# A change to a kernel

A Trainium2 kernel in raw Bass. Each change is traced through the code before it is run; then its result is given, and at the end why.

## The inputs

From the reference program:

~~~python
kernel_name = 'mk_adaln_d1_jaxref_r8_1d7159'
~~~

The reference program's inputs, by name, type and shape:

~~~text
L0_attn_x: float32 [16, 256, 128]
L0_attn_Wq: float32 [128, 128]
L0_attn_Wk: float32 [128, 128]
L0_attn_Wv: float32 [128, 128]
L0_attn_Wo: float32 [128, 128]
L0_ffn_Wqkv: float32 [6, 128, 3072]
L0_ffn_q_scale: float32 [6, 64]
L0_ffn_k_scale: float32 [6, 64]
L0_ffn_Wo: float32 [6, 1024, 128]
L0_ffn_ln_g: float32 [6, 128]
L0_ffn_ln_b: float32 [6, 128]
L0_ffn_W1: float32 [6, 128, 682]
L0_ffn_b1: float32 [6, 682]
L0_ffn_W2: float32 [6, 341, 128]
L0_ffn_b2: float32 [6, 128]
L0_c: float32 [16, 128]
L0_wmod: float32 [128, 768]
~~~

## The kernel

This version passes the check below. Parts that the changes do not touch are left out, as marked.

~~~python
from contextlib import ExitStack
import numpy as np
import concourse.bass as bass
from concourse import mybir
F32 = mybir.dt.float32
BF16 = mybir.dt.bfloat16
ACT = mybir.ActivationFunctionType
ALU = mybir.AluOpType
AX = mybir.AxisListType
P = 128
D = 128
B, S = 16, 256
TPB = S // P
NT = B * TPB
DEPTH = 6
H, DH = 16, 64
INNER = H * DH
PAIRS = H // 2
WIN = 32
WIDE = WIN + P
F = 341
FCH = [(0, 128), (128, 128), (256, 85)]
HPC = 8
CH = HPC * DH
KQ = 4
AT = NT + 1
YT = NT + 2
OT = 2 * NT + 1
FT = 4
NF = NT // FT
MASKED = -1.0e30
EPS = 1e-5
RMS_SCALE = float(D) ** -0.5
POOL_SETUP = 9
QK_SCALE = 8.0
ATT1_SCALE = float(D) ** -0.5
CR = 2
CHUNK_COL = [INNER, 0, INNER + CH, CH, 2 * INNER, 2 * INNER + CH]
def build(nc, a_x, a_wq, a_wk, a_wv, a_wo, f_wqkv, f_qs, f_ks, f_wo, f_g, f_b, f_w1, f_b1, f_w2, f_b2,
          c_in, wmod, ident_in, masks_in, center_in, rope_in, out):
    with ExitStack() as ctx:
        def sb(name, shape, dt=F32):
            return ctx.enter_context(nc.sbuf_tensor(name, shape, dt))
        def sem(name):
            return ctx.enter_context(nc.semaphore(name))
        bank = [ctx.enter_context(nc.psum_tensor(f"bank{i}", [P, 512], F32)) for i in range(8)]
# ... lines 47 to 53 left out
        neg_half = sb("neg_half", [P, HPC])
# ... lines 55 to 111 left out
        rc = sb("rc", [P, 2, CH])
        rs = sb("rs", [P, 2, CH])
        rsum = sb("rsum", [P, 2, CH])
        rot = sb("rot", [P, CH])
        n2 = sb("n2", [P, KQ, HPC])
        n2g = sb("n2g", [P, KQ, HPC])
        rn = sb("rn", [P, 2, KQ, HPC])
# ... lines 119 to 125 left out
        psm = sb("psm", [P, 2, 2])
        pinv = sb("pinv", [P, 2, 2])
# ... lines 128 to 148 left out
        chunk_done, sq_done, prod_done, red_done = (sem(n) for n in ("chunk_done", "sq_done", "prod_done", "red_done"))
        rsum_done, guard_done, rn_done, rot_done = (sem(n) for n in ("rsum_done", "guard_done", "rn_done", "rot_done"))
        rot_turned, t_copied, v_done = (sem(n) for n in ("rot_turned", "t_copied", "v_done"))
        ktail_done, vtail_done = sem("ktail_done"), sem("vtail_done")
        sims_done, max_done, shift_done, exp_done, inv_done, norm_done = (
            sem(n) for n in ("sims_done", "max_done", "shift_done", "exp_done", "inv_done", "norm_done"))
# ... lines 155 to 163 left out
        G = [bank[0], bank[1]]
        T = bank[2]
        SIM = [bank[3], bank[4]]
        PT = bank[5]
        O = bank[6]
        Z = bank[7]
        FH = [(bank[5], bank[6]), (bank[0], bank[1])]
        FT_B, FYC, FHT, FZ = bank[2], bank[3], bank[4], bank[7]
        N_CONST, N_ATTN, N_FFN = 12, 4, 7
        DA, AA, PA, GA = 26, 12, 7, 4
        def settle(eng):
            eng.wait_ge(pool_setup, POOL_SETUP)
        block = ctx.enter_context(nc.Block())
        @block.sync
        def _(sp):
# ... lines 179 to 187 left out
            with sp.Fori(0, DEPTH) as L:
# ... lines 189 to 203 left out
                with sp.Fori(0, B) as j:
                    sp.wait_ge(v_done, (L * AT + j * 2) * 2 + (2 + CR))
                    sp.wait_ge(pv_done, (L * NT + j * 2) * PAIRS + CR)
                    sp.dma_start(vt[:], v[P - WIN:P, 0, :]).then_inc(vtail_done, 16)
            for i in range(4):
                part = slice(i * NT // 4, (i + 1) * NT // 4)
                sp.wait_ge(gated, i + 1)
                sp.dma_start(o_dram[:, part, :], x[:, 1 + i * NT // 4:1 + (i + 1) * NT // 4, :]).then_inc(out_done, 16)
            sp.wait_ge(out_done, 64)
        @block.gpsimd
        def _(pool):
            for s in (xs_ready, rsum_done, guard_done, rn_done, rot_done, f_var, f_rstd, f_hm):
                pool.sem_inc(s, CR)
            nc.gpsimd.memset(neg_half[:], -0.5).then_inc(pool_setup, 1)
            nc.gpsimd.memset(eps[:], EPS).then_inc(pool_setup, 1)
            nc.gpsimd.memset(x[:, 0, :], 0.0).then_inc(pool_setup, 1)
            nc.gpsimd.memset(x[:, NT + 1:, :], 0.0).then_inc(pool_setup, 1)
            nc.gpsimd.memset(oT[:], 0.0).then_inc(pool_setup, 1)
            nc.gpsimd.memset(yTf[:, :, :, 0:1], 0.0).then_inc(pool_setup, 1)
            nc.gpsimd.memset(yT[:, :, 0:1], 0.0).then_inc(pool_setup, 1)
            pool.wait_ge(pool_setup, POOL_SETUP - 2)
            nc.gpsimd.memset(qT[0:DH, :, 1], 0.0).then_inc(pool_setup, 1)
            pool.wait_ge(pool_setup, POOL_SETUP - 1)
            nc.gpsimd.memset(qT[DH:P, :, 0], 0.0).then_inc(pool_setup, 1)
            pool.wait_ge(pool_setup, POOL_SETUP)
            with pool.Fori(0, B) as b:
                for half in range(2):
                    pool.wait_ge(m_act, b * AA + (3, AA)[half])
                    nc.gpsimd.tensor_tensor(var1[:], ssq[:], eps[:, 0:TPB], ALU.add).then_inc(m_pool, 1)
                    pool.wait_ge(m_pool, b * GA + (2 * half + 1))
                    nc.gpsimd.tensor_tensor(rstd[:], var1[:], neg_half[:, 0:TPB], ALU.pow).then_inc(m_pool, 1)
            def load_x(tile):
                nc.gpsimd.tensor_copy(xs[:], x[:, tile, :].rearrange("p a d -> p (a d)")).then_inc(xs_ready, 1)
            def rotate(a, following, par):
                for c in range(KQ):
                    n = a * KQ + c
                    slot = c % 2
                    pool.wait_ge(prod_done, n + (1 + CR))
                    if slot:
                        pool.wait_ge(rot_turned, n + (CR - 1))
                    nc.gpsimd.tensor_tensor(rsum[:, slot, :], rc[:, slot, :], rs[:, slot, :], ALU.add).then_inc(rsum_done, 1)
                    if c == 0:
                        load_x(following)
                    settle(pool)
                    pool.wait_ge(red_done, n + (1 + CR))
                    nc.gpsimd.tensor_scalar(n2g[:, c, :], n2[:, c, :], 1e-24, None, ALU.max).then_inc(guard_done, 1)
                    pool.wait_ge(guard_done, n + (1 + CR))
                    nc.gpsimd.tensor_tensor(rn[:, par, c, :], n2g[:, c, :], neg_half[:], ALU.pow).then_inc(rn_done, 1)
                    if slot == 0:
                        pool.wait_ge(rn_done, n + (1 + CR))
                        pool.wait_ge(rot_turned, n + (CR - 1))
                        nc.gpsimd.tensor_tensor(
                            rot[:].rearrange("p (h d) -> p h d", d=DH),
                            rsum[:, slot, :].rearrange("p (h d) -> p h d", d=DH),
                            rn[:, par, c, :, None].to_broadcast([P, HPC, DH]), ALU.mult).then_inc(rot_done, 1)
            with pool.Fori(0, DEPTH) as L:
                pool.wait_ge(attn_w_in, (L + 1) * (16 * N_ATTN))
                pool.wait_ge(x_full, (L + 1) * B)
                for i in range(4):
                    s = scales[:, i // 2, :].rearrange("p (x d) -> p x d", x=2)
                    if i % 2:
                        s = s[:, ::-1, :]
                    for t in range(TPB):
                        nc.gpsimd.tensor_tensor(
                            tables[:, i, t, :].rearrange("p (x d) -> p x d", x=2),
                            rope[:, i, t, :].rearrange("p (x d) -> p x d", x=2), s, ALU.mult).then_inc(tables_done, 1)
                load_x(bass.ds(1, 1))
                rotate(L * AT, bass.ds(2, 1), 0)
# ... lines 272 to 274 left out
                def rstd_ffn(k, slot):
                    pool.wait_ge(f_ss, k * FT + (FT + CR))
                    nc.gpsimd.tensor_tensor(vaf[:], ssf[:], eps[:, 0:FT], ALU.add).then_inc(f_var, 1)
                    pool.wait_ge(f_var, k + (1 + CR))
                    nc.gpsimd.tensor_tensor(rsf[:, slot, :], vaf[:], neg_half[:, 0:FT], ALU.pow).then_inc(f_rstd, 1)
                rstd_ffn(L * (NF + 1), 0)
                with pool.Fori(0, NF // 2) as f:
                    for slot in range(2):
                        k = L * (NF + 1) + f * 2 + slot
                        m = (L * NF + f * 2 + slot) * FT
                        for i in range(FT):
                            pool.wait_ge(f_gelu, m + (i + 1 + CR))
                            pool.wait_ge(f_hT, m + (i - 1 + CR))
                            nc.gpsimd.tensor_tensor(hm[:, i % 2, :], ha[:, i % 2, :], gg[:, i % 2, :], ALU.mult).then_inc(f_hm, 1)
                            if i == 1:
                                rstd_ffn(k + 1, 1 - slot)
        @block.scalar
        def _(act):
# ... lines 293 to 318 left out
                act.wait_ge(m_dve, b * DA + 24)
                nc.scalar.activation(sqj[:, 0, :], xc[:, 0, :], ACT.Square, scale=RMS_SCALE, accum_out=ssq[:, 0:1]).then_inc(m_act, 1)
                nc.scalar.activation(sqj[:, 1, :], xc[:, 1, :], ACT.Square, scale=RMS_SCALE, accum_out=ssq[:, 1:2]).then_inc(m_act, 1)
            def exps(g, s, N, par):
                act.wait_ge(shift_done, g + (s + 1 + CR))
                act.wait_ge(pt_done, g + (s - 1 + CR))
                slot = s % 2
                for h in range(2):
                    c, col = (1 if s < 4 else 3), (2 * s + h) % HPC
                    last = nc.scalar.activation(pr[:, slot, h, 0:N], SIM[slot][:, h * N:(h + 1) * N], ACT.Exp,
                                                scale=rn[:, par, c, col:col + 1], bias=shift[:, slot, h:h + 1],
                                                accum_out=psm[:, slot, h:h + 1])
                last.then_inc(exp_done, 1)
            def pt_copy(g, s, par):
                act.wait_ge(pt_done, g + (s + 1 + CR))
                act.wait_ge(pv_done, g + (s - 1 + CR))
                n = 2 * P + (2 * WIN if par else 0)
                nc.scalar.activation(pT[:, s % 2, 0:n], PT[:, 0:n], ACT.Copy).then_inc(pt_copied, 1)
            def o_copy(pairs, u, w, half):
                act.wait_ge(pv_done, pairs + CR)
                act.wait_ge(wo_done, w + ((0 if half else 1) + CR))
                nc.scalar.activation(oT[:, 4 * half:4 * half + 4, :], O[:].rearrange("p (c t) -> p c t", c=4),
                                     ACT.Copy).then_inc(o_copied, 1)
            def y_copy(y, par):
                if par:
                    act.wait_ge(xT_done, y + (1 + CR))
                    act.wait_ge(yT_ready, y + CR)
                    nc.scalar.activation(yT[64:P, 1, 0:1], yT[64:P, 0, P:P + 1], ACT.Copy)
                else:
                    act.wait_ge(xT_done, y + (1 + CR))
                nc.scalar.activation(yT[0:64, par, 0:P], T[0:64, 0:P], ACT.Copy)
                nc.scalar.activation(yT[64:P, par, 1:P + 1], T[64:P, 0:P], ACT.Copy).then_inc(yT_ready, 1)
            def square(a, c):
                act.wait_ge(chunk_done, a * 6 + (c + 1 + CR))
                act.wait_ge(red_done, a * KQ + (c - 1 + CR))
                nc.scalar.activation(sq[:, c % 2, :], G[c % 2][:], ACT.Square).then_inc(sq_done, 1)
            def t_copy(a, c, par):
                act.wait_ge(rot_turned, a * KQ + (c + 1 + CR))
                half = slice(4 * (c // 2), 4 * (c // 2) + 4)
                src = T[:].rearrange("p (c t) -> p c t", c=4)
                if c % 2:
                    nc.scalar.activation(qT[0:DH, par, 0, half, :], src[0:DH], ACT.Copy)
                    nc.scalar.activation(qT[DH:P, par, 1, half, :], src[DH:P], ACT.Copy).then_inc(t_copied, 1)
                    return
                if par:
                    dst = kTo[:, half, WIN:WIDE]
                else:
                    dst = kTe[:, half, :]
                nc.scalar.activation(dst, src, ACT.Copy).then_inc(t_copied, 1)
            def v_copy(a, c, par):
                act.wait_ge(chunk_done, a * 6 + (KQ + c + 1 + CR))
                nc.scalar.activation(v[:, par, c * CH:(c + 1) * CH], G[c % 2][:], ACT.Copy).then_inc(v_done, 1)
            def tile(b, a, y, w, u, par, batch):
                g = b * PAIRS
                N = WIDE if par else P
                nxt = 1 - par
                exps(g, 0, N, par)
                for s in range(PAIRS):
                    if s + 1 < PAIRS:
                        exps(g, s + 1, N, par)
                    pt_copy(g, s, par)
                    if s == 0:
                        o_copy(g, u, w, 1)
                        t_copy(a - 1, 3, par)
                        square(a, 0)
                    if s == 1:
                        square(a, 1)
                    if s == 2:
                        y_copy(y + 1, par)
                    if s == 3:
                        if nxt:
                            act.wait_ge(sims_done, g + (5 + CR))
                            nc.scalar.activation(kTo[:, :, 0:WIN], kTe[:, :, P - WIN:P], ACT.Copy).then_inc(ktail_done, 1)
                        square(a, 2)
                    if s == 4:
                        square(a, 3)
                        t_copy(a, 0, nxt)
                    if s == 5:
                        o_copy(g + 4, u + 1, w, 0)
                        t_copy(a, 1, nxt)
                    if s == 6:
                        if not nxt:
                            act.wait_ge(vtail_done, batch * 16 + 16)
                        v_copy(a, 0, nxt)
                    if s == 7:
                        t_copy(a, 2, nxt)
                v_copy(a, 1, nxt)
            with act.Fori(0, DEPTH) as L:
                y_copy(L * YT, 0)
                for c in range(KQ):
# ... lines 409 to 412 left out
                    t_copy(L * AT, c, 0)
                y_copy(L * YT + 1, 1)
                t_copy(L * AT, 2, 0)
                with act.Fori(0, B) as j:
                    for par in range(2):
                        t = j * 2 + par
                        tile(L * NT + t, L * AT + t + 1, L * YT + t + 1, L * (NT + 1) + t, L * OT + t * 2, par, L * B + j)
                t_copy(L * AT + NT, 3, 0)
                o_copy((L + 1) * (NT * PAIRS), (L + 1) * OT - 1, L * (NT + 1) + NT, 1)
                act.wait_ge(w1c_mm, L + (1 + CR))
                nc.scalar.activation(w1c[:, 0:F], bank[0][:, 0:F], ACT.Copy)
                nc.scalar.activation(w1c[:, F:2 * F], bank[1][:, 0:F], ACT.Copy).then_inc(w1c_done, 1)
                def front(k, slot):
                    act.wait_ge(f_xT, k + (1 + CR))
                    turned = FT_B[:].rearrange("p (b t) -> p b t", b=FT // TPB)
                    nc.scalar.activation(yTf[0:64, slot, :, 0:S], turned[0:64], ACT.Copy)
                    nc.scalar.activation(yTf[64:P, slot, :, 1:S + 1], turned[64:P], ACT.Copy).then_inc(f_yT, 1)
                def squares(k):
                    act.wait_ge(f_yc, k + (1 + CR))
                    for i in range(FT):
                        nc.scalar.activation(sqf[:, i, :], FYC[:, i * P:(i + 1) * P], ACT.Square, scale=RMS_SCALE,
                                             accum_out=ssf[:, i:i + 1]).then_inc(f_ss, 1)
# ... lines 435 to 453 left out
        def _(dve):
# ... lines 455 to 470 left out
            with dve.Fori(0, B) as b:
# ... lines 472 to 474 left out
                def centred(first, src):
                    nc.vector.tensor_reduce(tsum[:], src, AX.X, ALU.add).then_inc(m_dve, 1)
                    dve.wait_ge(m_dve, at + first)
                    nc.vector.tensor_scalar(nmean[:], tsum[:], -1.0 / D, None, ALU.mult).then_inc(m_dve, 1)
                    dve.wait_ge(m_dve, at + (first + 1))
                    nc.vector.tensor_tensor(xc[:], src, nmean[:, :, None].to_broadcast([P, TPB, D]),
                                            ALU.add).then_inc(m_dve, 1)
# ... lines 482 to 499 left out
                dve.wait_ge(m_dve, at + 11)
                nc.vector.tensor_tensor(h1s[:], h1[:], mod[:, 0:1, :].to_broadcast([P, TPB, D]), ALU.add).then_inc(m_dve, 1)
                dve.wait_ge(m_pe, b * PA + 3)
                nc.vector.tensor_copy(v1[:], bank[5][:, 0:S].rearrange("p (t d) -> p t d", t=TPB)).then_inc(m_dve, 1)
                dve.wait_ge(m_pe, b * PA + 4)
                nc.vector.tensor_reduce(nm1[:, 0:1], bank[6][:, 0:P], AX.X, ALU.max, negate=True).then_inc(m_dve, 1)
                nc.vector.tensor_reduce(nm1[:, 1:2], bank[6][:, P:P + S], AX.X, ALU.max, negate=True).then_inc(m_dve, 1)
                dve.wait_ge(m_dve, at + 15)
                nc.vector.tensor_scalar(nms1[:], nm1[:], ATT1_SCALE, None, ALU.mult).then_inc(m_dve, 1)
                dve.wait_ge(m_act, b * AA + 8)
                nc.vector.reciprocal(rin1[:], sum1[:]).then_inc(m_dve, 1)
                dve.wait_ge(m_dve, at + 17)
                nc.vector.tensor_scalar(p1[:, 0:P], p1[:, 0:P], rin1[:, 0:1], None, ALU.mult).then_inc(m_dve, 1)
                nc.vector.tensor_scalar(p1[:, P:P + S], p1[:, P:P + S], rin1[:, 1:2], None, ALU.mult).then_inc(m_dve, 1)
                dve.wait_ge(m_pe, b * PA + 7)
                nc.vector.tensor_tensor(att1[:], bank[1][:, 0:S].rearrange("p (t d) -> p t d", t=TPB),
                                        ga[:, None, :].to_broadcast([P, TPB, D]), ALU.mult).then_inc(m_dve, 1)
                dve.wait_ge(m_dve, at + 20)
                nc.vector.tensor_tensor(xn[:], x1[:, tiles, :], att1[:], ALU.add).then_inc(m_dve, 1)
                dve.wait_ge(m_dve, at + 21)
                centred(22, xn[:])
                nc.vector.tensor_copy(x1[:, tiles, :], xn[:])
                dve.wait_ge(m_pool, b * GA + 4)
                for t in range(TPB):
                    nc.vector.scalar_tensor_tensor(out=h1[:, t, :], in0=xc[:, t, :], scalar=rstd[:, t:t + 1], in1=mod[:, 4, :],
                                                   op0=ALU.mult, op1=ALU.mult).then_inc(m_dve, 1)
                dve.wait_ge(m_dve, at + 26)
                nc.vector.tensor_tensor(x[:, stream, :], h1[:], mod[:, 3:4, :].to_broadcast([P, TPB, D]), ALU.add).then_inc(x_full, 1)
            def products(a, c, par):
                dve.wait_ge(sq_done, a * KQ + (c + 1 + CR))
                dve.wait_ge(rsum_done, a * KQ + (c - 1 + CR))
                slot, which = c % 2, 2 * (c % 2)
                nc.vector.tensor_tensor(rc[:, slot, :].rearrange("p (h d) -> p h d", d=DH),
                                        G[slot][:].rearrange("p (h d) -> p h d", d=DH),
                                        tables[:, which, par:par + 1, :].to_broadcast([P, HPC, DH]), ALU.mult)
                nc.vector.tensor_tensor(
                    rs[:, slot, :].rearrange("p (h x d) -> p h x d", x=2, d=DH // 2),
                    G[slot][:].rearrange("p (h x d) -> p h x d", x=2, d=DH // 2)[:, :, ::-1, :],
                    tables[:, which + 1, par:par + 1, :].to_broadcast([P, HPC, DH]).rearrange("p h (x d) -> p h x d", x=2),
                    ALU.mult).then_inc(prod_done, 1)
            def norms(a, c):
                dve.wait_ge(sq_done, a * KQ + (c + 1 + CR))
                nc.vector.tensor_reduce(n2[:, c, :], sq[:, c % 2, :].rearrange("p (h d) -> p h d", d=DH), AX.X,
                                        ALU.add).then_inc(red_done, 1)
            def maxima(g, s, N):
                dve.wait_ge(sims_done, g + (s + 1 + CR))
                nc.vector.tensor_reduce(nmax[:, s % 2, :], SIM[s % 2][:, 0:2 * N].rearrange("p (h n) -> p h n", h=2), AX.X,
                                        ALU.max, negate=True).then_inc(max_done, 1)
            def shifts(g, a, s, par):
                dve.wait_ge(max_done, g + (s + 1 + CR))
                if s % 4 == 0:
                    dve.wait_ge(rn_done, a * KQ + ((4 if s else 2) + CR))
                c, col = (1 if s < 4 else 3), (2 * s) % HPC
                nc.vector.tensor_tensor(shift[:, s % 2, :], nmax[:, s % 2, :], rn[:, par, c, col:col + 2],
                                        ALU.mult).then_inc(shift_done, 1)
            def normalise(g, s, N):
                slot = s % 2
                dve.wait_ge(exp_done, g + (s + 1 + CR))
                nc.vector.reciprocal(pinv[:, slot, :], psm[:, slot, :]).then_inc(inv_done, 1)
                dve.wait_ge(inv_done, g + (s + 1 + CR))
                for h in range(2):
                    last = nc.vector.tensor_scalar(pr[:, slot, h, 0:N], pr[:, slot, h, 0:N], pinv[:, slot, h:h + 1], None, ALU.mult)
                last.then_inc(norm_done, 1)
            def update(w, at):
                dve.wait_ge(wo_done, w + (1 + CR))
                xt = x[:, at, :].rearrange("p a d -> p (a d)")
                nc.vector.tensor_tensor(xt, Z[:, 0:D], xt, ALU.add).then_inc(x_upd, 1)
            def tile(b, a, w, par, at):
                g = b * PAIRS
                N = WIDE if par else P
                nxt = 1 - par
                for s in range(2):
                    maxima(g, s, N)
                    shifts(g, a - 1, s, par)
                normalise(g, 0, N)
                chunk_of = {1: 0, 2: 1, 4: 2, 5: 3}
                for s in range(PAIRS):
                    if s + 2 < PAIRS:
                        maxima(g, s + 2, N)
                    if s in chunk_of:
                        products(a, chunk_of[s], nxt)
                    if s + 2 < PAIRS:
                        shifts(g, a - 1, s + 2, par)
                    if s + 1 < PAIRS:
                        normalise(g, s + 1, N)
                    if s in chunk_of:
                        norms(a, chunk_of[s])
                    if s == 3:
                        update(w, at)
            with dve.Fori(0, DEPTH) as L:
                dve.wait_ge(tables_done, L * 8 + 8)
                for c in range(KQ):
                    products(L * AT, c, 0)
                    norms(L * AT, c)
                with dve.Fori(0, B) as j:
                    for par in range(2):
                        t = j * 2 + par
                        tile(L * NT + t, L * AT + t + 1, L * (NT + 1) + t, par, bass.ds(t, 1))
                update(L * (NT + 1) + NT, bass.ds(NT, 1))
                dve.wait_ge(ffn_w_in, (L + 1) * (16 * N_FFN))
                nc.vector.tensor_scalar(w1g[:], w1[:], lng[:, 0:1], None, ALU.mult)
                nc.vector.tensor_copy(lnb_l[:], lnb[:, 0:1].to_broadcast([P, P])).then_inc(w1g_done, 1)
                dve.wait_ge(x_upd, (L + 1) * (NT + 1) + CR)
                dve.wait_ge(bias_mm, L + (1 + CR))
                nc.vector.tensor_tensor(bias1[:, 0:F], bank[5][:, 0:F], b1r[:, 0:F], ALU.add)
                nc.vector.tensor_tensor(bias1[:, F:2 * F], bank[6][:, 0:F], b1r[:, F:2 * F], ALU.add).then_inc(bias_done, 1)
                def front(k, slot, at):
                    nc.vector.tensor_tensor(xbf[:, slot], x[:, at, :], b2r[:, None, :].to_broadcast([P, FT, D]), ALU.add)
                    nc.vector.tensor_copy(xsf[:], x[:, at, :]).then_inc(f_xs, 1)
                front(L * (NF + 1), 0, bass.ds(1, FT))
                with dve.Fori(0, NF // 2) as f:
                    for slot in range(2):
# ... lines 612 to 617 left out
                        for i in range(FT):
# ... lines 619 to 623 left out
                            nc.vector.scalar_tensor_tensor(out=ha[:, i % 2, :], in0=ba[:, 0:F], scalar=rsf[:, slot, i:i + 1],
                                                           in1=bias1[:, 0:F], op0=ALU.mult, op1=ALU.add).then_inc(f_hb, 1)
                        dve.wait_ge(f_z, r + (1 + CR))
                        dve.wait_ge(f_xs, k + (1 + CR))
# ... lines 628 to 640 left out
        def _(pe):
# ... lines 642 to 682 left out
            def x_turn(y):
                pe.wait_ge(xs_ready, y + (1 + CR))
                nc.tensor.transpose(T[:, 0:P], xs[:], ident[:]).then_inc(xT_done, 1)
            def chunk(a, y, c, par):
                if c == 0:
                    pe.wait_ge(yT_ready, y + (1 + CR))
                if c < 2:
                    pe.wait_ge(v_done, a * 2 + (c - 1 + CR))
                else:
                    pe.wait_ge(prod_done, a * KQ + (c - 1 + CR))
                mm(G[c % 2][:], yT[:, par, 0:P], wqkv[:, CHUNK_COL[c]:CHUNK_COL[c] + CH],
                   start=True, stop=True).then_inc(chunk_done, 1)
            def turn(a, c):
                if c % 2:
                    pe.wait_ge(rsum_done, a * KQ + (c + 1 + CR))
                    src = rsum[:, 1, :]
                else:
                    pe.wait_ge(rot_done, a * 2 + (c // 2 + 1 + CR))
                    src = rot[:]
                for i in range(4):
                    last = nc.tensor.transpose(T[:, i * P:(i + 1) * P], src[:, i * P:(i + 1) * P], ident[:])
                last.then_inc(rot_turned, 1)
            def sims(g, a, s, par, batch):
                if s == 0:
                    pe.wait_ge(t_copied, a * KQ + (2 + CR))
                    if par:
                        pe.wait_ge(ktail_done, batch + (1 + CR))
                if s == 4:
                    pe.wait_ge(t_copied, a * KQ + (4 + CR))
                pe.wait_ge(exp_done, g + (s - 1 + CR))
                N = WIDE if par else P
                kT, mask = (kTo, mask_odd) if par else (kTe, mask_even)
                bk = SIM[s % 2]
                mm(bk[:, 0:2 * N].rearrange("p (h n) -> p h n", h=2), identb[:], mask[:, None, :].to_broadcast([P, 2, N]),
                   start=True, stop=False, skip_group_check=True)
                for h in range(2):
                    last = mm(bk[:, h * N:(h + 1) * N], qT[:, par, h, s, :], kT[:, s, :], start=False, stop=(h == 1),
                              skip_group_check=True)
                last.then_inc(sims_done, 1)
            def p_turn(g, s, par):
                pe.wait_ge(norm_done, g + (s + 1 + CR))
                pe.wait_ge(pt_copied, g + (s + CR))
                slot = s % 2
                own = WIN if par else 0
                for h in range(2):
                    last = nc.tensor.transpose(PT[:, h * P:(h + 1) * P], pr[:, slot, h, own:own + P], ident[:])
                if par:
                    for h in range(2):
                        last = nc.tensor.transpose(PT[0:WIN, 2 * P + h * WIN:2 * P + (h + 1) * WIN], pr[0:WIN, slot, h, 0:WIN],
                                                   ident[0:WIN, 0:WIN])
                last.then_inc(pt_done, 1)
            def outputs(g, a, u, s, par, batch):
                pe.wait_ge(pt_copied, g + (s + 1 + CR))
                if s == 0:
                    pe.wait_ge(v_done, a * 2 + (1 + CR))
                    if par:
                        pe.wait_ge(vtail_done, batch * 16 + 16)
                if s == 4:
                    pe.wait_ge(v_done, a * 2 + (2 + CR))
# ... lines 742 to 753 left out
            def project(u, w):
                pe.wait_ge(o_copied, u + (1 + CR))
                pe.wait_ge(x_upd, w + CR)
                for c in range(PAIRS):
                    last = mm(Z[:, 0:D], oT[:, c, :], wo[:, c, :], start=(c == 0), stop=(c == PAIRS - 1))
                last.then_inc(wo_done, 1)
            def tile(b, a, y, w, u, par, batch):
                g = b * PAIRS
                nxt = 1 - par
                chunk_of = {0: 0, 1: 1, 3: 2, 4: 3, 6: 4, 7: 5}
                sims(g, a - 1, 0, par, batch)
                sims(g, a - 1, 1, par, batch)
                for s in range(PAIRS):
                    if s + 2 < PAIRS:
                        sims(g, a - 1, s + 2, par, batch)
                    if s in chunk_of:
                        chunk(a, y, chunk_of[s], nxt)
                    p_turn(g, s, par)
                    if s == 0:
                        pe.wait_ge(t_copied, a * KQ + (CR - 1))
                        turn(a - 1, 3)
                    if s == 2:
                        pe.wait_ge(t_copied, a * KQ + CR)
                        x_turn(y + 1)
                    if s == 4:
                        pe.wait_ge(yT_ready, y + (2 + CR))
                        turn(a, 0)
                    if s == 5:
                        pe.wait_ge(t_copied, a * KQ + (1 + CR))
                        turn(a, 1)
                    if s == 7:
                        pe.wait_ge(t_copied, a * KQ + (2 + CR))
                        turn(a, 2)
                    if s >= 1:
                        outputs(g, a - 1, u, s - 1, par, batch)
                    if s == 2:
                        project(u, w)
                outputs(g, a - 1, u, PAIRS - 1, par, batch)
            with pe.Fori(0, DEPTH) as L:
# ... lines 793 to 797 left out
                turn(L * AT, 0)
                pe.wait_ge(t_copied, L * (AT * KQ) + (1 + CR))
                turn(L * AT, 1)
                pe.wait_ge(t_copied, L * (AT * KQ) + (2 + CR))
                x_turn(L * YT + 1)
                pe.wait_ge(yT_ready, L * YT + (2 + CR))
                turn(L * AT, 2)
                with pe.Fori(0, B) as j:
                    for par in range(2):
                        t = j * 2 + par
                        tile(L * NT + t, L * AT + t + 1, L * YT + t + 1, L * (NT + 1) + t, L * OT + t * 2, par, L * B + j)
                pe.wait_ge(t_copied, (L + 1) * (AT * KQ) + (CR - 1))
                turn(L * AT + NT, 3)
                project((L + 1) * OT - 1, L * (NT + 1) + NT)
                pe.wait_ge(x_upd, (L + 1) * (NT + 1) + CR)
                pe.wait_ge(v_done, (L + 1) * (2 * AT) + CR)
                pe.wait_ge(t_copied, (L + 1) * (KQ * AT) + CR)
                pe.wait_ge(w1g_done, L + (1 + CR))
                for i in range(2):
# ... lines 817 to 823 left out
                def x_turns(k):
                    pe.wait_ge(f_xs, k + (1 + CR))
                    for i in range(FT):
                        last = nc.tensor.transpose(FT_B[:, i * P:(i + 1) * P], xsf[:, i, :], ident[:])
                    last.then_inc(f_xT, 1)
                def centred_rows(k, slot):
                    pe.wait_ge(f_yT, k + (1 + CR))
                    pe.wait_ge(f_ss, k * FT + CR)
                    for i in range(FT):
                        last = mm(FYC[:, i * P:(i + 1) * P], yTf[:, slot, i // TPB, (i % TPB) * P:(i % TPB + 1) * P], center[:],
                                  start=True, stop=True)
                    last.then_inc(f_yc, 1)
                def hidden(m, slot, i):
                    pe.wait_ge(f_hb, m + (i - 1 + CR))
                    for half in (1, 0):
                        last = mm(FH[i % 2][half][:, 0:F], yTf[:, slot, i // TPB, (i % TPB) * P:(i % TPB + 1) * P],
                                  w1c[:, half * F:(half + 1) * F], start=True, stop=True)
                    last.then_inc(f_h, 1)
# ... lines 842 to 891 left out
_INS = ['L0_attn_x', 'L0_attn_Wq', 'L0_attn_Wk', 'L0_attn_Wv', 'L0_attn_Wo', 'L0_ffn_Wqkv', 'L0_ffn_q_scale',
        'L0_ffn_k_scale', 'L0_ffn_Wo', 'L0_ffn_ln_g', 'L0_ffn_ln_b', 'L0_ffn_W1', 'L0_ffn_b1', 'L0_ffn_W2',
        'L0_ffn_b2', 'L0_c', 'L0_wmod']
def kernel(**inputs):
# ... lines 896 to 900 left out
    for name, a in named:
        arrays[f"in_{name}"] = a
        args.append(nc.dram_tensor(f"in_{name}", a.shape, mybir.dt.from_np(a.dtype), kind="ExternalInput").ap())
    args.append(nc.dram_tensor("out_0", (B, S, D), F32, kind="ExternalOutput").ap())
# ... lines 905 to 908 left out
~~~

## The check

Each version is built for the chip and then run in the instruction-level simulator with its race detector on. The run must end, and the outputs must be finite and agree with the reference within bounds. A version can fail by a data race, a semaphore race, a deadlock, NaN or inf, wrong values, a read of memory that it has not written, or a refusal by the build. The simulator fills memory that was never written with NaN and refuses most reads of bytes that still belong to an earlier tile.

## Change 1, to the kernel above

~~~diff
--- before.py
+++ after.py
@@ -25,6 +25,7 @@
 KQ = 4
 AT = NT + 1
 YT = NT + 2
+ST = NT * PAIRS + 2
 OT = 2 * NT + 1
 FT = 4
 NF = NT // FT
@@ -35,7 +36,7 @@
 QK_SCALE = 8.0
 ATT1_SCALE = float(D) ** -0.5
 CR = 2
-CHUNK_COL = [INNER, 0, INNER + CH, CH, 2 * INNER, 2 * INNER + CH]
+CHUNK_COL = [0, INNER, CH, INNER + CH, 2 * INNER, 2 * INNER + CH]
 def build(nc, a_x, a_wq, a_wk, a_wv, a_wo, f_wqkv, f_qs, f_ks, f_wo, f_g, f_b, f_w1, f_b1, f_w2, f_b2,
           c_in, wmod, ident_in, masks_in, center_in, rope_in, out):
     with ExitStack() as ctx:
@@ -234,28 +235,33 @@
                     nc.gpsimd.tensor_tensor(rstd[:], var1[:], neg_half[:, 0:TPB], ALU.pow).then_inc(m_pool, 1)
             def load_x(tile):
                 nc.gpsimd.tensor_copy(xs[:], x[:, tile, :].rearrange("p a d -> p (a d)")).then_inc(xs_ready, 1)
+            def rotary_sum(a, c):
+                n = a * KQ + c
+                pool.wait_ge(prod_done, n + (1 + CR))
+                if c % 2 == 0:
+                    pool.wait_ge(rot_turned, n + (CR - 1))
+                nc.gpsimd.tensor_tensor(rsum[:, c % 2, :], rc[:, c % 2, :], rs[:, c % 2, :], ALU.add).then_inc(rsum_done, 1)
+            def norm_factor(a, c, par):
+                settle(pool)
+                pool.wait_ge(red_done, a * KQ + (c + 1 + CR))
+                done = a * KQ + (c + (0 if c % 2 else 2) + CR)
+                nc.gpsimd.tensor_scalar(n2g[:, c, :], n2[:, c, :], 1e-24, None, ALU.max).then_inc(guard_done, 1)
+                pool.wait_ge(guard_done, done)
+                nc.gpsimd.tensor_tensor(rn[:, par, c, :], n2g[:, c, :], neg_half[:], ALU.pow).then_inc(rn_done, 1)
             def rotate(a, following, par):
-                for c in range(KQ):
-                    n = a * KQ + c
-                    slot = c % 2
-                    pool.wait_ge(prod_done, n + (1 + CR))
-                    if slot:
-                        pool.wait_ge(rot_turned, n + (CR - 1))
-                    nc.gpsimd.tensor_tensor(rsum[:, slot, :], rc[:, slot, :], rs[:, slot, :], ALU.add).then_inc(rsum_done, 1)
+                for c in (0, 2):
+                    rotary_sum(a, c)
                     if c == 0:
                         load_x(following)
-                    settle(pool)
-                    pool.wait_ge(red_done, n + (1 + CR))
-                    nc.gpsimd.tensor_scalar(n2g[:, c, :], n2[:, c, :], 1e-24, None, ALU.max).then_inc(guard_done, 1)
-                    pool.wait_ge(guard_done, n + (1 + CR))
-                    nc.gpsimd.tensor_tensor(rn[:, par, c, :], n2g[:, c, :], neg_half[:], ALU.pow).then_inc(rn_done, 1)
-                    if slot == 0:
-                        pool.wait_ge(rn_done, n + (1 + CR))
-                        pool.wait_ge(rot_turned, n + (CR - 1))
-                        nc.gpsimd.tensor_tensor(
-                            rot[:].rearrange("p (h d) -> p h d", d=DH),
-                            rsum[:, slot, :].rearrange("p (h d) -> p h d", d=DH),
-                            rn[:, par, c, :, None].to_broadcast([P, HPC, DH]), ALU.mult).then_inc(rot_done, 1)
+                    rotary_sum(a, c + 1)
+                    norm_factor(a, c + 1, par)
+                    pool.wait_ge(rn_done, a * KQ + (c + 1 + CR))
+                    pool.wait_ge(rot_turned, a * KQ + (c + CR))
+                    nc.gpsimd.tensor_tensor(
+                        rot[:].rearrange("p (h d) -> p h d", d=DH),
+                        rsum[:, 1, :].rearrange("p (h d) -> p h d", d=DH),
+                        rn[:, par, c + 1, :, None].to_broadcast([P, HPC, DH]), ALU.mult).then_inc(rot_done, 1)
+                    norm_factor(a, c, par)
             with pool.Fori(0, DEPTH) as L:
                 pool.wait_ge(attn_w_in, (L + 1) * (16 * N_ATTN))
                 pool.wait_ge(x_full, (L + 1) * B)
@@ -319,12 +325,13 @@
                 act.wait_ge(m_dve, b * DA + 24)
                 nc.scalar.activation(sqj[:, 0, :], xc[:, 0, :], ACT.Square, scale=RMS_SCALE, accum_out=ssq[:, 0:1]).then_inc(m_act, 1)
                 nc.scalar.activation(sqj[:, 1, :], xc[:, 1, :], ACT.Square, scale=RMS_SCALE, accum_out=ssq[:, 1:2]).then_inc(m_act, 1)
-            def exps(g, s, N, par):
-                act.wait_ge(shift_done, g + (s + 1 + CR))
+            def exps(e, g, s, par):
+                N = WIDE if par else P
+                act.wait_ge(shift_done, e + (s + 1 + CR))
                 act.wait_ge(pt_done, g + (s - 1 + CR))
                 slot = s % 2
                 for h in range(2):
-                    c, col = (1 if s < 4 else 3), (2 * s + h) % HPC
+                    c, col = (0 if s < 4 else 2), (2 * s + h) % HPC
                     last = nc.scalar.activation(pr[:, slot, h, 0:N], SIM[slot][:, h * N:(h + 1) * N], ACT.Exp,
                                                 scale=rn[:, par, c, col:col + 1], bias=shift[:, slot, h:h + 1],
                                                 accum_out=psm[:, slot, h:h + 1])
@@ -356,7 +363,7 @@
                 act.wait_ge(rot_turned, a * KQ + (c + 1 + CR))
                 half = slice(4 * (c // 2), 4 * (c // 2) + 4)
                 src = T[:].rearrange("p (c t) -> p c t", c=4)
-                if c % 2:
+                if c % 2 == 0:
                     nc.scalar.activation(qT[0:DH, par, 0, half, :], src[0:DH], ACT.Copy)
                     nc.scalar.activation(qT[DH:P, par, 1, half, :], src[DH:P], ACT.Copy).then_inc(t_copied, 1)
                     return
@@ -368,33 +375,34 @@
             def v_copy(a, c, par):
                 act.wait_ge(chunk_done, a * 6 + (KQ + c + 1 + CR))
                 nc.scalar.activation(v[:, par, c * CH:(c + 1) * CH], G[c % 2][:], ACT.Copy).then_inc(v_done, 1)
-            def tile(b, a, y, w, u, par, batch):
+            def tile(e, b, a, y, w, u, par, batch):
                 g = b * PAIRS
-                N = WIDE if par else P
                 nxt = 1 - par
-                exps(g, 0, N, par)
                 for s in range(PAIRS):
                     if s + 1 < PAIRS:
-                        exps(g, s + 1, N, par)
+                        exps(e, g, s + 1, par)
+                    else:
+                        exps(e + PAIRS, g + PAIRS, 0, nxt)
+                    if s == 0:
+                        o_copy(g, u, w, 1)
+                    if s == 5:
+                        o_copy(g + 4, u + 1, w, 0)
                     pt_copy(g, s, par)
                     if s == 0:
-                        o_copy(g, u, w, 1)
+                        square(a, 0)
                         t_copy(a - 1, 3, par)
-                        square(a, 0)
                     if s == 1:
                         square(a, 1)
-                    if s == 2:
+                    if s == 3:
                         y_copy(y + 1, par)
-                    if s == 3:
                         if nxt:
-                            act.wait_ge(sims_done, g + (5 + CR))
+                            act.wait_ge(sims_done, e + (5 + CR))
                             nc.scalar.activation(kTo[:, :, 0:WIN], kTe[:, :, P - WIN:P], ACT.Copy).then_inc(ktail_done, 1)
                         square(a, 2)
                     if s == 4:
                         square(a, 3)
                         t_copy(a, 0, nxt)
                     if s == 5:
-                        o_copy(g + 4, u + 1, w, 0)
                         t_copy(a, 1, nxt)
                     if s == 6:
                         if not nxt:
@@ -402,7 +410,7 @@
                         v_copy(a, 0, nxt)
                     if s == 7:
                         t_copy(a, 2, nxt)
-                v_copy(a, 1, nxt)
+                        v_copy(a, 1, nxt)
             with act.Fori(0, DEPTH) as L:
                 y_copy(L * YT, 0)
                 for c in range(KQ):
@@ -413,10 +421,12 @@
                     t_copy(L * AT, c, 0)
                 y_copy(L * YT + 1, 1)
                 t_copy(L * AT, 2, 0)
+                exps(L * ST, L * (NT * PAIRS), 0, 0)
                 with act.Fori(0, B) as j:
                     for par in range(2):
                         t = j * 2 + par
-                        tile(L * NT + t, L * AT + t + 1, L * YT + t + 1, L * (NT + 1) + t, L * OT + t * 2, par, L * B + j)
+                        tile(L * ST + t * PAIRS, L * NT + t, L * AT + t + 1, L * YT + t + 1, L * (NT + 1) + t, L * OT + t * 2, par, L * B + j)
+                exps(L * ST + NT * PAIRS, (L + 1) * (NT * PAIRS), 1, 0)
                 t_copy(L * AT + NT, 3, 0)
                 o_copy((L + 1) * (NT * PAIRS), (L + 1) * OT - 1, L * (NT + 1) + NT, 1)
                 act.wait_ge(w1c_mm, L + (1 + CR))
@@ -528,7 +538,7 @@
             def products(a, c, par):
                 dve.wait_ge(sq_done, a * KQ + (c + 1 + CR))
                 dve.wait_ge(rsum_done, a * KQ + (c - 1 + CR))
-                slot, which = c % 2, 2 * (c % 2)
+                slot, which = c % 2, 2 - 2 * (c % 2)
                 nc.vector.tensor_tensor(rc[:, slot, :].rearrange("p (h d) -> p h d", d=DH),
                                         G[slot][:].rearrange("p (h d) -> p h d", d=DH),
                                         tables[:, which, par:par + 1, :].to_broadcast([P, HPC, DH]), ALU.mult)
@@ -541,22 +551,25 @@
                 dve.wait_ge(sq_done, a * KQ + (c + 1 + CR))
                 nc.vector.tensor_reduce(n2[:, c, :], sq[:, c % 2, :].rearrange("p (h d) -> p h d", d=DH), AX.X,
                                         ALU.add).then_inc(red_done, 1)
-            def maxima(g, s, N):
-                dve.wait_ge(sims_done, g + (s + 1 + CR))
+            def maxima(e, s, par):
+                N = WIDE if par else P
+                dve.wait_ge(sims_done, e + (s + 1 + CR))
                 nc.vector.tensor_reduce(nmax[:, s % 2, :], SIM[s % 2][:, 0:2 * N].rearrange("p (h n) -> p h n", h=2), AX.X,
                                         ALU.max, negate=True).then_inc(max_done, 1)
-            def shifts(g, a, s, par):
-                dve.wait_ge(max_done, g + (s + 1 + CR))
+            def shifts(e, a, s, par):
+                dve.wait_ge(max_done, e + (s + 1 + CR))
                 if s % 4 == 0:
                     dve.wait_ge(rn_done, a * KQ + ((4 if s else 2) + CR))
-                c, col = (1 if s < 4 else 3), (2 * s) % HPC
+                c, col = (0 if s < 4 else 2), (2 * s) % HPC
                 nc.vector.tensor_tensor(shift[:, s % 2, :], nmax[:, s % 2, :], rn[:, par, c, col:col + 2],
                                         ALU.mult).then_inc(shift_done, 1)
-            def normalise(g, s, N):
+            def inverses(e, s):
+                dve.wait_ge(exp_done, e + (s + 1 + CR))
+                nc.vector.reciprocal(pinv[:, s % 2, :], psm[:, s % 2, :]).then_inc(inv_done, 1)
+            def normalise(e, s, par):
+                N = WIDE if par else P
                 slot = s % 2
-                dve.wait_ge(exp_done, g + (s + 1 + CR))
-                nc.vector.reciprocal(pinv[:, slot, :], psm[:, slot, :]).then_inc(inv_done, 1)
-                dve.wait_ge(inv_done, g + (s + 1 + CR))
+                dve.wait_ge(inv_done, e + (s + 1 + CR))
                 for h in range(2):
                     last = nc.vector.tensor_scalar(pr[:, slot, h, 0:N], pr[:, slot, h, 0:N], pinv[:, slot, h:h + 1], None, ALU.mult)
                 last.then_inc(norm_done, 1)
@@ -564,37 +577,38 @@
                 dve.wait_ge(wo_done, w + (1 + CR))
                 xt = x[:, at, :].rearrange("p a d -> p (a d)")
                 nc.vector.tensor_tensor(xt, Z[:, 0:D], xt, ALU.add).then_inc(x_upd, 1)
-            def tile(b, a, w, par, at):
-                g = b * PAIRS
-                N = WIDE if par else P
+            def tile(e, a, w, par, at):
                 nxt = 1 - par
-                for s in range(2):
-                    maxima(g, s, N)
-                    shifts(g, a - 1, s, par)
-                normalise(g, 0, N)
                 chunk_of = {1: 0, 2: 1, 4: 2, 5: 3}
+                steps = [(e, a - 1, s, par) for s in range(PAIRS)] + [(e + PAIRS, a, s, nxt) for s in range(2)]
                 for s in range(PAIRS):
-                    if s + 2 < PAIRS:
-                        maxima(g, s + 2, N)
+                    me, ma, ms, mp = steps[s + 2]
+                    ne, _, ns, n_par = steps[s + 1]
+                    maxima(me, ms, mp)
+                    inverses(ne, ns)
+                    shifts(me, ma, ms, mp)
+                    normalise(ne, ns, n_par)
+                    if s == 3:
+                        update(w, at)
                     if s in chunk_of:
                         products(a, chunk_of[s], nxt)
-                    if s + 2 < PAIRS:
-                        shifts(g, a - 1, s + 2, par)
-                    if s + 1 < PAIRS:
-                        normalise(g, s + 1, N)
-                    if s in chunk_of:
                         norms(a, chunk_of[s])
-                    if s == 3:
-                        update(w, at)
             with dve.Fori(0, DEPTH) as L:
                 dve.wait_ge(tables_done, L * 8 + 8)
                 for c in range(KQ):
                     products(L * AT, c, 0)
                     norms(L * AT, c)
+                for s in range(2):
+                    maxima(L * ST, s, 0)
+                    shifts(L * ST, L * AT, s, 0)
+                inverses(L * ST, 0)
+                normalise(L * ST, 0, 0)
                 with dve.Fori(0, B) as j:
                     for par in range(2):
                         t = j * 2 + par
-                        tile(L * NT + t, L * AT + t + 1, L * (NT + 1) + t, par, bass.ds(t, 1))
+                        tile(L * ST + t * PAIRS, L * AT + t + 1, L * (NT + 1) + t, par, bass.ds(t, 1))
+                inverses(L * ST + NT * PAIRS, 1)
+                normalise(L * ST + NT * PAIRS, 1, 0)
                 update(L * (NT + 1) + NT, bass.ds(NT, 1))
                 dve.wait_ge(ffn_w_in, (L + 1) * (16 * N_FFN))
                 nc.vector.tensor_scalar(w1g[:], w1[:], lng[:, 0:1], None, ALU.mult)
@@ -693,23 +707,23 @@
                 mm(G[c % 2][:], yT[:, par, 0:P], wqkv[:, CHUNK_COL[c]:CHUNK_COL[c] + CH],
                    start=True, stop=True).then_inc(chunk_done, 1)
             def turn(a, c):
-                if c % 2:
+                if c % 2 == 0:
                     pe.wait_ge(rsum_done, a * KQ + (c + 1 + CR))
-                    src = rsum[:, 1, :]
+                    src = rsum[:, 0, :]
                 else:
                     pe.wait_ge(rot_done, a * 2 + (c // 2 + 1 + CR))
                     src = rot[:]
                 for i in range(4):
                     last = nc.tensor.transpose(T[:, i * P:(i + 1) * P], src[:, i * P:(i + 1) * P], ident[:])
                 last.then_inc(rot_turned, 1)
-            def sims(g, a, s, par, batch):
+            def sims(e, a, s, par, batch):
                 if s == 0:
                     pe.wait_ge(t_copied, a * KQ + (2 + CR))
                     if par:
                         pe.wait_ge(ktail_done, batch + (1 + CR))
                 if s == 4:
                     pe.wait_ge(t_copied, a * KQ + (4 + CR))
-                pe.wait_ge(exp_done, g + (s - 1 + CR))
+                pe.wait_ge(exp_done, e + (s - 1 + CR))
                 N = WIDE if par else P
                 kT, mask = (kTo, mask_odd) if par else (kTe, mask_even)
                 bk = SIM[s % 2]
@@ -719,8 +733,8 @@
                     last = mm(bk[:, h * N:(h + 1) * N], qT[:, par, h, s, :], kT[:, s, :], start=False, stop=(h == 1),
                               skip_group_check=True)
                 last.then_inc(sims_done, 1)
-            def p_turn(g, s, par):
-                pe.wait_ge(norm_done, g + (s + 1 + CR))
+            def p_turn(e, g, s, par):
+                pe.wait_ge(norm_done, e + (s + 1 + CR))
                 pe.wait_ge(pt_copied, g + (s + CR))
                 slot = s % 2
                 own = WIN if par else 0
@@ -757,30 +771,30 @@
                 for c in range(PAIRS):
                     last = mm(Z[:, 0:D], oT[:, c, :], wo[:, c, :], start=(c == 0), stop=(c == PAIRS - 1))
                 last.then_inc(wo_done, 1)
-            def tile(b, a, y, w, u, par, batch):
+            def tile(e, b, a, y, w, u, par, batch):
                 g = b * PAIRS
                 nxt = 1 - par
                 chunk_of = {0: 0, 1: 1, 3: 2, 4: 3, 6: 4, 7: 5}
-                sims(g, a - 1, 0, par, batch)
-                sims(g, a - 1, 1, par, batch)
                 for s in range(PAIRS):
                     if s + 2 < PAIRS:
-                        sims(g, a - 1, s + 2, par, batch)
+                        sims(e, a - 1, s + 2, par, batch)
+                    if s == 5:
+                        pe.wait_ge(t_copied, a * KQ + (1 + CR))
+                        turn(a, 1)
                     if s in chunk_of:
                         chunk(a, y, chunk_of[s], nxt)
-                    p_turn(g, s, par)
+                    p_turn(e, g, s, par)
+                    if s + 2 >= PAIRS:
+                        sims(e + PAIRS, a, s + 2 - PAIRS, nxt, batch)
                     if s == 0:
                         pe.wait_ge(t_copied, a * KQ + (CR - 1))
                         turn(a - 1, 3)
-                    if s == 2:
+                    if s == 3:
                         pe.wait_ge(t_copied, a * KQ + CR)
                         x_turn(y + 1)
                     if s == 4:
                         pe.wait_ge(yT_ready, y + (2 + CR))
                         turn(a, 0)
-                    if s == 5:
-                        pe.wait_ge(t_copied, a * KQ + (1 + CR))
-                        turn(a, 1)
                     if s == 7:
                         pe.wait_ge(t_copied, a * KQ + (2 + CR))
                         turn(a, 2)
@@ -802,14 +816,18 @@
                 x_turn(L * YT + 1)
                 pe.wait_ge(yT_ready, L * YT + (2 + CR))
                 turn(L * AT, 2)
+                sims(L * ST, L * AT, 0, 0, L * B)
+                sims(L * ST, L * AT, 1, 0, L * B)
                 with pe.Fori(0, B) as j:
                     for par in range(2):
                         t = j * 2 + par
-                        tile(L * NT + t, L * AT + t + 1, L * YT + t + 1, L * (NT + 1) + t, L * OT + t * 2, par, L * B + j)
+                        tile(L * ST + t * PAIRS, L * NT + t, L * AT + t + 1, L * YT + t + 1, L * (NT + 1) + t, L * OT + t * 2, par,
+                             L * B + j)
                 pe.wait_ge(t_copied, (L + 1) * (AT * KQ) + (CR - 1))
                 turn(L * AT + NT, 3)
                 project((L + 1) * OT - 1, L * (NT + 1) + NT)
                 pe.wait_ge(x_upd, (L + 1) * (NT + 1) + CR)
+                pe.wait_ge(exp_done, (L + 1) * ST + CR)
                 pe.wait_ge(v_done, (L + 1) * (2 * AT) + CR)
                 pe.wait_ge(t_copied, (L + 1) * (KQ * AT) + CR)
                 pe.wait_ge(w1g_done, L + (1 + CR))
~~~

### Trace

1. Hunks in diff order.
 - Constants: `ST = NT * PAIRS + 2` is added; `CHUNK_COL` now puts Q in chunks 0 and 2 and K in chunks 1 and 3.
 - Pool: `rotate` is split into `rotary_sum` and `norm_factor`; touches `rsum`, `rot`, `n2g`, `rn`, `rsum_done`, `guard_done`, `rn_done`, `rot_done`.
 - ACT: `exps` takes a separate index `e` and reads `rn` rows 0/2; `t_copy` parity flips; in `tile` the `exps`, `o_copy`, `square`, `y_copy` and `v_copy` calls move; one `exps` goes before the loop and one after it.
 - DVE: `products` table choice flips; `inverses` is split from `normalise`; two steps of the next tile are run ahead; `update` moves.
 - PE: `turn` sources swap; `sims` and `p_turn` use `e`; the first two `sims` of the next tile run at s=6,7; `x_turn` goes to s=3 and `turn(a, 1)` to the top of s=5; a wait on `exp_done` is added before the FFN.

2. Is the Q/K swap consistent? Old chunk 0 was column INNER (K), tables 0/1, `rot`, `kTe`/`kTo`. New chunk 1 is INNER, slot 1, `which = 2 - 2 * 1 = 0`, `src = rot[:]`, K branch of `t_copy`. New chunk 0 is column 0, `which = 2`, `rsum[:, 0, :]`, `qT`. The unnormalised Q takes its factor from `rn` row 0 for s<4 and row 2 after, in both `exps` and `shifts`. `rot` uses `rn[:, par, c + 1]`, rows 1/3. All six places agree.

3. Pool counts, a=0, CR=2. Order: rsum0, load, rsum1, norm1, rot, norm0, rsum2, rsum3, norm3, rot, norm2. `done` is 3 for c=1 (first guard), 4 for c=0 (second), 5 for c=3, 6 for c=2, matching issue order. The rot waits on `rn_done` 3 and 5: first and third. `shifts` waits for 2+CR=4 at s=0, so rows 1 and 0 are both done, and 6 at s=4. Correct.

4. Pool buffer reuse. `rsum[:,0]` is now read by `turn(a,0)` and `turn(a,2)`; rsum2 waits `rot_turned >= 4a+1+CR`, and the next rsum0 waits for `4a-1+CR` in its own a, that is turn(a-1,2). `rsum[:,1]` is read only by rot on Pool, with the same partition range, and norm of c follows with a guard wait before rsum1 or rsum3 is written. `rot` at c=2 waits `rot_turned >= 4a+2+CR`, turn(a,1). RAW of rsum1 by rot: the guard and rn waits are on later instructions of the same partitions on the strict FIFO Pool queue, and the per-core hazard of the Trainium skill's GPSIMD page concerns partitions of a different core, absent here.

5. `n2` reuse: can norms(a,0) overwrite row 0 before norm_factor(a-1,0) reads it? products(a,0) waits `rsum_done >= 4a-1+CR`, rsum(a-1,2), issued after Pool waited for that guard. Row 1: rsum(a-1,3), later than guard 1. Rows 2/3: products(a,2) waits for rsum(a,0), issued after all of rotate(a-1). Closed.

6. Index `e`. Per layer, with NT=32, ST=258. sims: 2 + 32·8. maxima and shifts: 2 + 256. exps: 1 + 256 + 1. inverses and normalise: 1 + 256 + 1. All reach 258. pt, pv and pt_copied stay on `g`, 256 per layer, and no dummy step touches them. Every wait on the six semaphores uses `e`, except PE's before the FFN, which uses `(L + 1) * ST + CR`: sims, maxima, shifts, exps, inverses, normalise, p_turn, and the ktail copy's `e + (5 + CR)`.

7. Slots across the run-ahead. `exps(e+8, g+8, 0)` waits `pt_done >= g+7+CR`, p_turn(6), the last reader of `pr` slot 0. sims(e+8,0) waits `exp_done >= e+7+CR`, exps(6), so SIM[0] is free; maxima precedes shift, which precedes exp. `shift` slot: shifts(s+2) follows inverses(s+1), which waited for exps(s+1). `psm`: exps(s+2) waits for shifts(s+2), issued after inverses(s) and its inv_done wait. `pinv` is separated by program order and `inv_done`.

8. Operands of early sims. At s=6, `t_copied >= 4a+2+CR` covers t_copy(a,0) (Q, heads half 0) and t_copy(a,1) (K half 0); pairs 0..3 need just these. For nxt=1, `ktail_done >= batch+1+CR` is met at ACT s=3 of the same j. For nxt=0, the tile is the first of the next j, and no tail is needed. `qT[:,nxt]` and `kT` of parity nxt were last read by tile t-1's sims, earlier on PE than turn(a,0).

9. `rn` reuse: norm_factor(a,0) overwrites `rn[:,nxt,0]`, read by exps and shifts of tile t-1. It follows norm_factor(a,1), which waits red_done of norms(a,1), DVE s=2, after inverses that waited for exp e+4. Closed, at the layer change too, since DVE drains both dummy steps before the next `products`.

10. Deadlock, middle tile. s=0: ACT exps(1) uses shift e+2 (previous DVE s=7); o_copy needs pv of the previous tile, whose pt_copy(7) already ran; pt_copy(0) needs p_turn(0); square needs chunk(a,0); t_copy(a-1,3) needs the turn issued after p_turn(0). PE s=2 sims(4) then has `t_copied`. PE s=3 x_turn needs `4a+CR`, met at ACT s=0; y_copy at ACT s=3 follows; turn(a,0) at s=4 needs its `yT_ready`. ACT s=4 square(a,3) needs chunk 3, which needs prod 2 from DVE s=2.

11. s=5: PE turn(a,1) needs t_copy(a,0), ACT s=4, and rot, which needs red 2 (DVE s=2). ACT o_copy needs pv g+4, PE outputs(3) at s=4, which uses pt_copy(3). rsum2 needs turn(a,0) and products(a,2), DVE s=4, and products(a,3) needs rsum1 and square(a,3), ACT s=4, so DVE s=5 moves. s=6: sims(e+8,0) needs t_copy(a,1), ACT s=5. DVE s=6 inverses(7) needs exps(7), ACT s=6, with shift e+8 from DVE s=5. s=7: ACT exps(e+8,0) needs shift e+9, DVE s=6, then pt_copy(7) releases the last outputs. No cycle.

12. T and yT. x_turn at s=3 follows t_copy(a-1,3); turn(a,0) follows y_copy; T is never rewritten uncopied. y_copy writes `yT[:,par]`, last read by chunk 5 of a-1, which v_copy(a-1,1) waited for. `xs`: load follows prod(a,0), hence chunk(a,0), hence y_copy of the previous x_turn.

13. Layer ends. First trip: with CR offsets (partly in left-out lines, but these semaphores used `+ CR` before), sims 0 waits `exp_done >= 1`. After the loop ACT runs exps(256+1): shift from DVE s=7, `pt_done` at all p_turns. FFN reuses bank3/bank4; the new `pe.wait_ge(exp_done, (L + 1) * ST + CR)` orders PE after the last ACT read, and DVE's maxima come before it. PE's collision rule per bank holds.

14. Dummy values. By the printed memset of `x[:, NT + 1:, :]` the run-ahead tile is zero, `load_x` permitting (its later calls are left out). q=k=0, n2 clamps to 1e-24, rn=1e12, sims equal the mask. Could this give NaN? Masked entries become -1e30·1e12 = -inf inside the affine, and the Trainium skill's ScalarE page gives exp(-inf)=0. An unmasked entry gives max 0, shift 0, sum at least 1. A row masked everywhere would give NaN, but a causal window keeps the diagonal; mask values are unseen. The dummy `pr` is never transposed.

15. Operands: all instructions keep their engines, shapes and memories; Pool still touches only SBUF, and no buffer grows.

16. Weighing: the riskiest new access is the dummy pair on SIM banks running into the FFN, closed by the added `exp_done` wait; second is the overflow in the zero tile, which ends as finite zeros. No fault stands; the forecast is a pass.

Verdict before the run: it passes the check (chance of passing: 86 in 100).

### Result

The version produced NaN or inf.

~~~text
NonfiniteError: dt.float32@bank3_set:[[512, 128], [1, 128]]_scaled_and_biased has 12688 nonfinite elements, 77.44140625%
~~~

## Trying a fix

The message names the scaled and biased input of an activation reading 128 by 128 elements of `bank3`, which is `SIM[0]`. That matches `exps(e + PAIRS, g + PAIRS, 0, nxt)` after tile 31: the run-ahead tile is zero, `n2g` is 1e-24, `rn` is 1e12, and `MASKED` times it is -1e42, past fp32. The count agrees: a causal window of 33 keeps 561 + 95·33 = 3696 of 16384 elements, leaving 12688 masked. Step 14 found this -inf but relied on Exp returning 0; the check rejects the value before Exp. The change's run-ahead first applied `rn` to that tile's mask. The product must stay finite; a smaller `MASKED` likely reaches both masks through left-out lines, covers `SIM[1]` too, and preserves the norm clamp.

~~~diff
--- before.py
+++ after.py
@@ -30,5 +30,5 @@
 FT = 4
 NF = NT // FT
-MASKED = -1.0e30
+MASKED = -1.0e20
 EPS = 1e-5
 RMS_SCALE = float(D) ** -0.5
~~~

Under the 1e12 clamp the largest masked product becomes -1e32, finite in fp32, and Exp still gives 0. Real rows keep products far below any score unless `rn` is near 1e-18. No count, buffer or order changes. The remaining risks are a mask built without `MASKED` in left-out lines, and a fault at the entry to the FFN or the next layer, which this stop hid. A pass is likely. Chance of passing: 86 in 100.

The patched version passed the check.

The pass confirms that the overflow in the run-ahead tile was the only fault the check met, and that `MASKED` does reach the mask, which the try had guessed from left-out lines. The patch cures it, since the product now stays finite; the patched version was not run on a chip. The whole run-ahead is kept, and only mask magnitude is given up. The clamp 1e-24 in `norm_factor` is another place, at the price of changing the norm of near-zero rows.

## Why change 1 failed

The deciding rule comes from the message: a nonfinite scaled-and-biased ACT input is refused, even if Exp would make it finite. The kernel before the change had the same `MASKED` and clamp, but its `exps` stopped at pair 7 of the last real tile, so the zero tile's factors never met a mask. Only the checker is known to object: the Trainium skill's ScalarE page gives exp(-Inf) = 0, and no `p_turn` reads the dummy `pr`.

The trace in hindsight. Step 14 went wrong. It asked only "Could this give NaN?", had the -inf in hand, and closed it with the ScalarE page's finite result for Exp. That page describes the chip; that the simulator would tolerate an infinity before the table lookup was assumed without checking. The check printed above fails on "NaN or inf", so this value called for a forecast of failure.

Step 14's remark that the mask values are unseen does not excuse it: `MASKED = -1.0e30`, the 1e-24 clamp and `scale=rn[:, par, c, col:col + 1]` are printed. Step 16 repeats the error with "the overflow in the zero tile, which ends as finite zeros", true of the result but not of the value on the way. The counts in steps 3, 7, 10 and 11 stand, and the patched version passed with no second fault behind the first.

To carry over. When a change runs a pipeline step ahead onto a padding tile of zeros, multiply the clamped norm factor by the mask constant and compare with fp32 range. This checker refuses an infinity in a scaled activation input even where the function's result is finite and unused.
